# A change to a kernel

A Trainium2 kernel in raw Bass. Each change is traced through the code before it is run; then its result is given, and at the end why.

## The inputs

From the reference program:

~~~python
kernel_name = 'mk_lm_tower_d1_tok_ids768_r4_78b94b'
~~~

The reference program's inputs, by name, type and shape:

~~~text
x: int32 [16, 128]
mask_BS_i1_0: int32 [16, 128]
L0_tok_word_emb: float32 [50257, 192]
L0_tok_pos_emb: float32 [512, 192]
L0_tok_type_emb: float32 [2, 192]
L0_tok_ln_gamma: float32 [192]
L0_tok_ln_beta: float32 [192]
L0_attn_w_qkv: float32 [576, 192]
L0_attn_w_proj: float32 [192, 192]
L0_attn_b_proj: float32 [192]
L0_ffn_Wsc: float32 [192, 4]
L0_ffn_bsc: float32 [4]
L0_ffn_W1c: float32 [4, 192, 768]
L0_ffn_b1c: float32 [4, 768]
L0_ffn_W2c: float32 [4, 768, 192]
L0_ffn_b2c: float32 [4, 192]
L0_ffn_Wsu: float32 [192, 4]
L0_ffn_bsu: float32 [4]
L0_ffn_W1u: float32 [4, 192, 768]
L0_ffn_b1u: float32 [4, 768]
L0_ffn_W2u: float32 [4, 768, 192]
L0_ffn_b2u: float32 [4, 192]
~~~

## The kernel

This version passes the check below. Parts that the changes do not touch are left out, as marked.

~~~python
from contextlib import ExitStack
import concourse.bass as bass
from concourse import mybir
F32 = mybir.dt.float32
F16 = mybir.dt.float16
BF16 = mybir.dt.bfloat16
I32 = mybir.dt.int32
ALU = mybir.AluOpType
ACT = mybir.ActivationFunctionType
AX = mybir.AxisListType.X
ds = bass.ds
P = 128
SEQS = 16
NT = SEQS
N = NT * P
D = 192
D2 = D - P
DX = 2 * P
# ... lines 19 to 22 left out
QC = CH * P
F = 768
FC = F // P
E = 4
CAP = N // E
TC = NT + E - 1
TU = (N - CAP) // P + E - 1
TT = TC + TU
EPS = 1e-5
XS = 2.0 ** 11
QS = 2.0 ** 4
VS = 2.0 ** -3
# ... lines 35 to 55 stand in the diff
        def sem(name):
            return ctx.enter_context(nc.semaphore(name))
        ident = sb("ident", [P, P], F32)
        before = sb("before", [P, P], F16)
        ones = sb("ones", [P, P], F16)
# ... lines 61 to 63 left out
        minus_half = sb("minus_half", [P, 1], F32)
# ... lines 65 to 71 stand in the diff
        pos_sb = sb("pos_sb", [P, D], F32)
# ... lines 73 to 78 left out
        b1_sb = sb("b1_sb", [P, 2 * E, FC], F32)
        b2_sb = sb("b2_sb", [P, 2 * E, D], F32)
        AC = 2 * QC + D + D
        w_hi = sb("w_hi", [P, AC], F16)
        w_lo = sb("w_lo", [P, AC], F16)
# ... lines 84 to 91 stand in the diff
        h = sb("h", [P, 2, D], F32)
# ... lines 93 to 105 left out
        k_lo = sb("k_lo", [P, 2, QC], F16)
        v_sb = sb("v_sb", [P, 2, HEADS, HD + 1], F32)
        rawmax = sb("rawmax", [P, RG, CH], F32)
        negmax = sb("negmax", [P, RG, CH], F32)
# ... lines 110 to 118 stand in the diff
        R2 = NT * 2
# ... lines 120 to 128 left out
        oh = sb("oh", [P, R2, E], F16)
# ... lines 130 to 142 stand in the diff
        tiles_i = sb("tiles_i", [P, E], I32)
        ends = sb("ends", [P, 3, 2 * E], F32)
        ge = sb("ge", [P, TC, E - 1], F32)
        tile_e = sb("tile_e", [P, TC], F32)
# ... lines 147 to 157 left out
        st = stage[:, :, :].rearrange("p a n -> p (a n)")
        oh_s = st[:, 0:N // 2].bitcast(F16).rearrange("p (t s) -> p t s", t=NT)
        at0 = N // 2 + 3 * F
# ... lines 161 to 164 left out
        out_f = sb("out_f", [P, TC], F32)
        experts = sb("experts", [1, TT], I32)
        idx_in = sb("idx_in", [P, TT], I32)
        idx_out = sb("idx_out", [P, TT], I32)
# ... lines 169 to 188 stand in the diff
        s_warm = sem("s_warm")
# ... lines 190 to 208 left out
        s_r = sem("s_r")
# ... lines 210 to 225 stand in the diff
        def has_piece(i):
            return within(i, 4 * E)
# ... lines 228 to 253 stand in the diff
            sp.dma_start(ids_sb[:, :], ids).then_inc(s_ids, 16)
            sp.dma_start(types_sb[:, :], types).then_inc(s_emb, 16)
            sp.dma_start(wide(ty[:, :, :]), type_emb.broadcast_to([P, 2 * D])).then_inc(s_emb, 16)
            sp.dma_start(pos_sb[:, :], pos).then_inc(s_emb, 16)
            sp.dma_start(st[:, 0:AC], wqkvp[0]).then_inc(s_wqkv, 16)
            sp.dma_start(st[:, AC:2 * AC], wqkvp[1]).then_inc(s_wqkv, 16)
            sp.dma_start(gamma_sb[:, :], gamma.broadcast_to([P, D])).then_inc(s_small, 16)
# ... lines 261 to 271 left out
            def body(i, par):
                if has_piece(i + 1) and not (isinstance(i, int) and i < 0):
                    upto(sp, s_esplit, i)
                    load_piece(i + 1, 1 - par)
                if within(i - 2, NT):
                    b = i - 2
                    sp.wait_ge(s_h2, b + 1)
                    upto(sp, s_out0, 16 * b)
                    sp.dma_start(out[ds(b * P, P), :], h2[:, par, :]).then_inc(s_out0, 16)
                    sp.wait_ge(s_xn2, 2 * b + 2)
                    upto(sp, s_x, 16 * b)
# ... lines 283 to 303 stand in the diff
                               base=0, pattern=[[1, P]], channel_multiplier=-1).then_inc(s_const, 1)
            pool.wait_ge(s_const, 3)
            pool.memset(low_rows[P // 2:P, :], XS).then_inc(s_const, 1)
            pool.wait_ge(s_const, 4)
            pool.iota(low_heads_i[:, :], pattern=[[0, 1]], base=0, channel_multiplier=1).then_inc(s_const, 1)
            pool.wait_ge(s_emb, 16 * 3)
            pool.tensor_tensor(pos_sb[:, :], pos_sb[:, :], ty[:, 0, :], ALU.add).then_inc(s_pt, 1)
# ... lines 311 to 362 left out
            steps(pool, body)
            pool.iota(iota_s[:, :], pattern=[[1, P]], base=0, channel_multiplier=0,
                      allow_small_or_imprecise_dtypes=True).then_inc(s_const, 1)
            pool.iota(iota_t[:, :], pattern=[[1, TC]], base=0, channel_multiplier=0,
# ... lines 367 to 399 stand in the diff
            act_e.wait_ge(s_const, 5)
            act_e.activation(w_hi[:, :], st[:, 0:AC], ACT.Copy, scale=XS).then_inc(s_whi, 1)
            act_e.activation(w_tmp[:, :], st[:, AC:2 * AC], ACT.Copy, scale=low_rows[:, :]).then_inc(s_whi, 1)
            act_e.activation(q_low[0:1, 0:1], ident[0:1, 0:1], ACT.Exp).then_inc(s_warm, 1)
            act_e.wait_ge(s_warm, 1)
            act_e.wait_ge(s_dconst, 1)
            def body(i, par):
                def exps(r):
                    if within(i, NT):
                        act_e.wait_ge(s_nmax, 2 * i + r // 2 + 1)
                        upto(act_e, s_PT[r], i)
                        for c in range(CH):
                            ins = act_e.activation(probs[:, r, c, :], bank[:, r, c * P:(c + 1) * P], ACT.Exp,
                                                   bias=negmax[:, r, c:c + 1], scale=SCORE)
                        ins.then_inc(s_P[r], 1)
                def evac_pt(r):
                    if within(i, NT):
                        act_e.wait_ge(s_PT[r], i + 1)
                        upto(act_e, s_O, i)
                        act_e.activation(probs_t[:, r, :, :].rearrange("p c k -> p (c k)"),
                                         bank[:, r, 0:QC], ACT.Copy).then_inc(s_PTe[r], 1)
                if within(i - 4, NT):
                    act_e.wait_ge(s_X2, i - 3)
                    upto(act_e, s_VY, i + 1)
                    act_e.activation(x2t[:, :, :].rearrange("p a t -> p (a t)"), bank[:, X2_BANK, 0:DX],
# ... lines 425 to 437 stand in the diff
                    act_e.wait_ge(s_K, i + 2)
                    act_e.activation(k_hi[:, 1 - par, :], bank[:, T_BANK, 0:QC], ACT.Copy,
                                     scale=UN * QS).then_inc(s_khi, 1)
                exps(2)
                if within(i + 1, NT):
                    act_e.wait_ge(s_Q, i + 2)
                    upto(act_e, s_q, i + 1)
                    act_e.activation(q_low[:, :], bank[:, Q_BANK, 0:QC], ACT.Copy,
                                     scale=low_heads[:, :]).then_inc(s_qlow, 1)
# ... lines 447 to 450 left out
                if within(i + 2, NT + 3):
                    act_e.wait_ge(s_T, i + 3)
                    upto(act_e, s_VY, i + 2)
                    lo, hi = (0 if within(i + 2, NT) else DX), (2 * DX if within(i - 1, NT) else DX)
                    act_e.activation(t_hi[:, lo:hi], bank[:, T_BANK, lo:hi], ACT.Copy, scale=XS).then_inc(s_Thi, 1)
                evac_pt(3)
# ... lines 457 to 496 stand in the diff
            dve.wait_ge(s_const, 5)
# ... lines 498 to 501 left out
            dve.tensor_scalar(low_heads[:, :], low_heads_i[:, :], UN * QS / HD, None, ALU.mult).then_inc(s_dconst, 1)
# ... lines 503 to 515 left out
            def body(i, par):
# ... lines 517 to 578 left out
                if within(i - 2, NT):
# ... lines 580 to 582 left out
                    stt(out=h2[:, par, :], in0=bank[:, V_BANK, D:2 * D], scalar=UN / VS,
                        in1=wide(hb[:, ds((i - 2) % 4, 1), :]), op0=ALU.mult, op1=ALU.add).then_inc(s_h2, 1)
                if within(i - 4, NT):
                    dve.tensor_copy(wide(logits[:, ds(i - 4, 1), :]),
                                    bank[:, V_BANK, QC:QC + 2 * E]).then_inc(s_lg, 1)
                if within(i - 2, NT):
# ... lines 589 to 597 stand in the diff
                    bn_stats(0, we[:, 1 - par, :], s_word, 16 * (j + 2))
                if within(j, NT + 3):
                    dve.wait_ge(s_Thi, i + 3)
                    lo, hi = (0 if within(j, NT) else DX), (2 * DX if within(i - 1, NT) else DX)
                    stt(out=t_lo[:, lo:hi], in0=bank[:, T_BANK, lo:hi], scalar=XS, in1=t_hi[:, lo:hi],
                        op0=ALU.mult, op1=ALU.subtract).then_inc(s_Tlo, 1)
# ... lines 604 to 609 left out
            count = [1]
            def own(*written):
                for ins in written:
                    ins.then_inc(s_r, 1)
                count[0] += len(written)
                dve.wait_ge(s_r, count[0])
# ... lines 616 to 618 left out
            spread = lambda t, n: t.unsqueeze(2).broadcast_to([P, n, E])
            own(dve.tensor_tensor(logits[:, :, :], logits[:, :, :],
                                  br_sb[:, :].unsqueeze(1).broadcast_to([P, NT, 2 * E]), ALU.add))
            dve.tensor_reduce(top[:, :], by_router, AX, ALU.max).then_inc(s_rd, 1)
            dve.wait_ge(s_rd, NT + 1)
            own(dve.tensor_tensor(lg[:, :, :], by_router, spread(top[:, :], R2), ALU.subtract))
            dve.wait_ge(s_ex, 1)
            own(dve.tensor_reduce(den[:, :], ex[:, :, :], AX, ALU.add))
            own(dve.reciprocal(rec[:, :], den[:, :]))
# ... lines 628 to 634 stand in the diff
                dve.tensor_tensor(seen[:, 0, :], eq[:, :, 1], eq[:, :, 0], ALU.max),
                dve.reciprocal(pm_rec[:, :], pmax[:, :]))
            own(dve.tensor_tensor(oh[:, :, 2], eq[:, :, 2], seen[:, 0, :], ALU.is_gt),
                dve.tensor_tensor(seen[:, 1, :], eq[:, :, 2], seen[:, 0, :], ALU.max),
# ... lines 639 to 647 stand in the diff
            def route_in(u):
# ... lines 649 to 659 stand in the diff
                n_t, t0 = (TC, 0) if u == 0 else (TU, TC)
                dve.wait_ge(s_ohx, u + 1)
                own(dve.tensor_reduce(valid[:, :], ohx[:, 0:NT, :], AX, ALU.add))
                own(dve.tensor_tensor(tokv[:, :], token1[:, :], valid[:, :], ALU.mult),
                    dve.tensor_tensor(scv[:, :], scale_r[:, :, u], valid[:, :], ALU.mult))
                dve.wait_ge(s_pre, u + 1)
# ... lines 666 to 680 left out
            def route_one_hots(u):
                n_t = TC if u == 0 else TU
                own(dve.tensor_copy(slot_i[:, :], slot[:, :]))
                own(dve.tensor_scalar(slot_hi[:, :], slot_i[:, :], 7, None, ALU.logical_shift_right),
                    dve.tensor_scalar(slot_lo[:, :], slot_i[:, :], P - 1, None, ALU.bitwise_and))
                own(dve.tensor_copy(slot_hf[:, :], slot_hi[:, :]),
                    dve.tensor_copy(slot_lf[:, :], slot_lo[:, :]))
                own(dve.tensor_tensor(oh_t[:, :, 0:n_t], slot_hf[:, :].unsqueeze(2).broadcast_to([P, NT, n_t]),
                                      iota_t[:, 0:n_t].unsqueeze(1).broadcast_to([P, NT, n_t]), ALU.is_equal),
                    dve.tensor_tensor(oh_s[:, :, :], slot_lf[:, :].unsqueeze(2).broadcast_to([P, NT, P]),
                                      iota_s[:, :].unsqueeze(1).broadcast_to([P, NT, P]), ALU.is_equal))
                for a, value in enumerate((tokv, scv)):
                    ins = dve.tensor_tensor(oh_m[:, :, a, 0:n_t], oh_t[:, :, 0:n_t],
                                            value[:, :].unsqueeze(2).broadcast_to([P, NT, n_t]), ALU.mult)
                ins.then_inc(s_perm, 1)
            def route_out(u):
                n_t, t0 = (TC, 0) if u == 0 else (TU, TC)
                dve.wait_ge(s_inv, u + 1)
                own(dve.tensor_copy(inv[:, :, 0:n_t],
                                    bank[:, 7, 256:256 + 2 * n_t].rearrange("p (a t) -> p a t", a=2)))
                dve.tensor_scalar(idx_in[:, t0:t0 + n_t], inv[:, 0, 0:n_t], -1.0, 0.0, ALU.add,
                                  ALU.max).then_inc(s_route, 1)
                own(dve.tensor_scalar(empty[:, 0:n_t], inv[:, 0, 0:n_t], 0.0, float(2 * N), ALU.is_equal, ALU.mult),
                    dve.tensor_copy(slot_scale[:, t0:t0 + n_t], inv[:, 1, 0:n_t]))
                own(stt(out=out_f[:, 0:n_t], in0=inv[:, 0, 0:n_t], scalar=-1.0, in1=empty[:, 0:n_t],
                        op0=ALU.add, op1=ALU.add))
                dve.tensor_copy(idx_out[:, t0:t0 + n_t], out_f[:, 0:n_t]).then_inc(s_route_out, 1)
            route_in(0)
# ... lines 709 to 753 stand in the diff
            pe.wait_ge(s_wsplit, 2)
            def transposed(b, at, rows):
                pe.transpose(bank[:, b, at:at + P], rows[:, 0:P], ident[:, :])
                return pe.transpose(bank[:, b, at + P:at + DX], rows[:, P:DX], ident[:, :])
            def five(out_ap, terms):
                for n, (lhs, rhs) in enumerate(terms):
                    ins = pe.matmul(out_ap, lhs, rhs, start=(n == 0), stop=(n == 4))
                return ins
            def parts(col, n):
                return w_hi[:, col:col + n], w_lo[:, col:col + n], w_mix[:, col:col + n]
            def body(i, par):
# ... lines 765 to 870 left out
                weighted(2)
# ... lines 872 to 889 stand in the diff
                at = bank[:, 7, 256:256 + 2 * n_t].rearrange("p (a t) -> p a t", a=2)
# ... lines 891 to 953 stand in the diff
    import numpy as np
    import concourse.bacc as bacc
    from concourse import mybir as mb
# ... lines 957 to 973 left out
    wr = np.concatenate([a["L0_ffn_Wsc"], a["L0_ffn_Wsu"]], axis=1)
    laid["wr"] = halves(wr).transpose(1, 0, 2)
    laid["br"] = np.concatenate([a["L0_ffn_bsc"], a["L0_ffn_bsu"]])[None]
    w1 = np.concatenate([a["L0_ffn_W1c"], a["L0_ffn_W1u"]])
# ... lines 978 to 984 left out
    arrays, args = {}, []
    for name in _ORDER:
        arrays[f"in_{name}"] = np.ascontiguousarray(laid[name])
# ... lines 988 to 994 stand in the diff
    return got.reshape(SEQS, P, D)
~~~

## The check

Each version is built for the chip and then run in the instruction-level simulator with its race detector on. The run must end, and the outputs must be finite and agree with the reference within bounds. A version can fail by a data race, a semaphore race, a deadlock, NaN or inf, wrong values, a read of memory that it has not written, or a refusal by the build. The simulator fills memory that was never written with NaN and refuses most reads of bytes that still belong to an earlier tile.

## Change 1, to the kernel above

~~~diff
--- before.py
+++ after.py
@@ -35,21 +35,24 @@
 GS = 2.0 ** 6
 UN = 1.0 / (XS * XS)
 SCORE = HD ** -0.5 / (QS * QS)
-TIE = 2.0 ** -28
-LOWER = 1.0 - 2.0 ** -24
 WE = 2 * F + FC * D
+W1 = 3 * F
+W2 = FC * D
+EW = W1 + 2 * W2
+LEVELS = 7
+STEPS = 15
+AHEAD = 4
+GB = AHEAD + 2
+YB = 3
 def upto(engine, semaphore, count):
     if not isinstance(count, int) or count > 0:
         engine.wait_ge(semaphore, count)
-def stages(first, second, swapped):
-    for stage in ((second, first) if swapped else (first, second)):
-        stage()
 def clip(count, most):
     return min(count, most) if isinstance(count, int) else count
 def within(i, n):
     return not isinstance(i, int) or 0 <= i < n
 def build(nc, ids, types, word, pos, type_emb, gamma, beta, wqkvp, b_proj,
-          wr, br, wexp, b1, b2, xrows, prow_dram, out):
+          wr, br, wexp, b1, b2, xrows, out):
     with ExitStack() as ctx:
         def sb(name, shape, dt):
             return ctx.enter_context(nc.sbuf_tensor(name, shape, dt))
@@ -65,7 +68,7 @@
         iota_s = sb("iota_s", [P, P], F32)
         iota_t = sb("iota_t", [P, TC], F32)
         token1 = sb("token1", [P, NT], F32)
-        tie = sb("tie", [P, P], BF16)
+        iota_m = sb("iota_m", [P, STEPS], F32)
         ids_sb = sb("ids_sb", [P, NT], I32)
         types_sb = sb("types_sb", [P, NT], I32)
         types_f = sb("types_f", [P, NT], F32)
@@ -84,8 +87,8 @@
         w_mix = sb("w_mix", [P, AC], F16)
         w_tmp = sb("w_tmp", [P, AC], F16)
         stage = sb("stage", [P, 2, WE], F32)
-        e_hi = sb("e_hi", [P, 2 * E, WE], F16)
-        e_lo = sb("e_lo", [P, 2 * E, WE], F16)
+        e_w = sb("e_w", [P, 2 * E, EW], F16)
+        w1 = sb("w1", [P, 2, W1], F16)
         piece_cols = ((0, 2 * F), (2 * F, WE))
         we = sb("we", [P, 2, D], F32)
         hg = sb("hg", [P, D], F32)
@@ -110,9 +113,12 @@
         probs = sb("probs", [P, RG, CH, P], F32)
         probs_t = sb("probs_t", [P, RG, CH, P], F32)
         rden = sb("rden", [P, HEADS, 1], F32)
-        HS = F + 4 * DX + 3 * D
-        hs = sb("hs", [P, HS], F32)
-        h2 = hs[:, 0:2 * D].rearrange("p (a d) -> p a d", a=2)
+        h2 = sb("h2", [P, 2, D], F32)
+        xg = sb("xg", [P, GB, DX], F32)
+        xg_hi = sb("xg_hi", [P, 2, DX], F16)
+        xg_lo = sb("xg_lo", [P, 2, DX], F16)
+        yb = sb("yb", [P, D], F32)
+        y = sb("y", [P, YB, D], F32)
         xn2 = sb("xn2", [P, 2, DX], F32)
         x2t = sb("x2t", [P, 2, P], F32)
         logits = sb("logits", [P, NT, 2 * E], F32)
@@ -130,13 +136,16 @@
         pm_rec = sb("pm_rec", [P, R2], F32)
         scale = sb("scale", [P, R2], F32)
         pm_c = sb("pm_c", [P, NT], F32)
-        pmt = sb("pmt", [NT, P], F32)
-        prow = sb("prow", [P, N], F32)
-        crow = sb("crow", [P, N], F32)
-        pml = sb("pml", [NT, P], F32)
-        less = sb("less", [P, 2, N], F16)
-        rank4 = sb("rank4", [P, NT, E], F32)
-        rank = sb("rank", [P, NT], F32)
+        keys = sb("keys", [P, NT, E], F32)
+        cand = sb("cand", [P, 2, E, STEPS], F32)
+        passed = sb("passed", [P, 2, E, STEPS + 1], F32)
+        above = sb("above", [P, 2, NT, E * STEPS], F16)
+        over = sb("over", [P, NT, E], F16)
+        under = sb("under", [P, NT, E], F32)
+        same = sb("same", [P, NT, E], F32)
+        rkx = sb("rkx", [P, NT + 1, E], F16)
+        n_over = sb("n_over", [P, E], F32)
+        late = sb("late", [P, 3, NT, E], F32)
         dropped = sb("dropped", [P, NT], F32)
         ohx = sb("ohx", [P, NT + 1, E], F16)
         tot = sb("tot", [P, E], F32)
@@ -169,20 +178,16 @@
         slot_scale = sb("slot_scale", [P, TT], F32)
         act = st[:, N // 2:N // 2 + 2 * F].rearrange("p (a f) -> p a f", a=2)
         act_hi = st[:, N // 2 + 2 * F:N // 2 + 3 * F].bitcast(F16).rearrange("p (a f) -> p a f", a=2)
-        act_lo = hs[:, 0:F].bitcast(F16).rearrange("p (a f) -> p a f", a=2)
-        xg = hs[:, F:F + 2 * DX].rearrange("p (a d) -> p a d", a=2)
-        xg_hi = hs[:, F + 2 * DX:F + 3 * DX].bitcast(F16).rearrange("p (a d) -> p a d", a=2)
-        xg_lo = hs[:, F + 3 * DX:F + 4 * DX].bitcast(F16).rearrange("p (a d) -> p a d", a=2)
-        yb = hs[:, F + 4 * DX:F + 4 * DX + D]
-        y = hs[:, F + 4 * DX + D:F + 4 * DX + 3 * D].rearrange("p (a d) -> p a d", a=2)
+        at1 = at0 + 2 * NT * TC
+        act_lo = st[:, at1:at1 + F].bitcast(F16).rearrange("p (a f) -> p a f", a=2)
         bank = ctx.enter_context(nc.psum_tensor("bank", [P, 8, 512], F32))
         V_BANK, X2_BANK, T_BANK, Q_BANK = 4, 5, 6, 7
         s_ids, s_emb, s_small, s_wqkv, s_biases, s_b2 = sem("s_ids"), sem("s_emb"), sem("s_small"), sem("s_wqkv"), sem("s_biases"), sem("s_b2")
         s_exp = [sem("s_exp0"), sem("s_exp1")]
         s_word = sem("s_word")
         s_out0, s_x = sem("s_out0"), sem("s_x")
-        s_pm_st, s_pm_ld = [sem("s_pm_st0"), sem("s_pm_st1")], sem("s_pm_ld")
-        s_gather, s_scatter = sem("s_gather"), sem("s_scatter")
+        s_gather = [sem(f"s_gather{n}") for n in range(GB)]
+        s_scatter = [sem(f"s_scatter{n}") for n in range(YB)]
         s_const, s_pconst, s_types, s_pt = sem("s_const"), sem("s_pconst"), sem("s_types"), sem("s_pt")
         s_dconst = sem("s_dconst")
         s_whi, s_wsplit, s_ehi, s_esplit = sem("s_whi"), sem("s_wsplit"), sem("s_ehi"), sem("s_esplit")
@@ -210,16 +215,16 @@
         s_ex = sem("s_ex")
         s_ohx, s_pre, s_perm, s_inv = sem("s_ohx"), sem("s_pre"), sem("s_perm"), sem("s_inv")
         s_route, s_route_out = sem("s_route"), sem("s_route_out")
-        s_pmc, s_pmT, s_pmt, s_pml = sem("s_pmc"), sem("s_pmT"), sem("s_pmt"), sem("s_pml")
-        s_crow, s_lt, s_less, s_cnt = sem("s_crow"), sem("s_lt"), sem("s_less"), sem("s_cnt")
+        s_above, s_cnt = sem("s_above"), sem("s_cnt")
+        s_rkx, s_rank = sem("s_rkx"), sem("s_rank")
+        s_w1 = sem("s_w1")
         s_XT, s_xhi, s_xlo = sem("s_XT"), sem("s_xhi"), sem("s_xlo")
         s_H = [sem("s_H0"), sem("s_H1")]
         s_g = [sem("s_g0"), sem("s_g1")]
         s_ghi, s_glo = sem("s_ghi"), sem("s_glo")
         s_Y, s_yb, s_y = sem("s_Y"), sem("s_yb"), sem("s_y")
-        N_CONST = 8
+        N_CONST = 9
         wide = lambda t: t.rearrange("p t d -> p (t d)")
-        all_hi, all_lo = wide(e_hi[:, :, :]), wide(e_lo[:, :, :])
         def steps(engine, body):
             for i in range(-2, NT + 4):
                 body(i, i % 2)
@@ -228,26 +233,12 @@
         def piece_at(i, par, tensor):
             a, b = piece_cols[par]
             return tensor[:, ds((i - par) * (WE // 2) + a, b - a)]
-        def late(t):
-            return isinstance(t, int) and t in (0, TC - 1, TC)
-        def slot_steps(engine, body, after, looked_up=None):
-            def lookup(first, n):
-                return nc.values_load_multi_w_load_instructions(
-                    experts[0:1, ds(first, n)], engines=[looked_up], min_val=0, max_val=2 * E - 1,
-                    skip_runtime_bounds_check_because="a count of E - 1 comparisons, plus 0 or E")[1]
-            def one(t, **kw):
-                e = (None, None)
-                if looked_up and 0 <= t <= TT:
-                    if t in (0, TC):
-                        engine.wait_ge(s_route, 1 + (t == TC))
-                    first = max(t - 1, 0)
-                    found = lookup(first, min(t, TT - 1) - first + 1)
-                    e = (found[0] if t > 0 else None, found[-1] if t < TT else None)
-                body(t, t % 2, e, **kw)
-            for t in range(-2, TT + 2):
-                one(t, ranks=t < NT)
-                if t in after:
-                    after[t]()
+        def lookup(engine, found, first, n):
+            got = nc.values_load_multi_w_load_instructions(
+                experts[0:1, ds(first, n)], engines=[engine], min_val=0, max_val=2 * E - 1,
+                skip_runtime_bounds_check_because="a count of E - 1 comparisons, plus 0 or E")[1]
+            for m in range(n):
+                found[first + m] = got[m]
         block = ctx.enter_context(nc.Block())
         @block.sync
         def _(sp):
@@ -283,21 +274,13 @@
                     sp.dma_start(xrows[ds(b * P, P), :], xn2[:, par, :]).then_inc(s_x, 16)
             steps(sp, body)
             sp.dma_start(wide(b2_sb[:, :, :]), b2.broadcast_to([P, 2 * E * D])).then_inc(s_b2, 16)
-            for row, (source, ready) in enumerate(((pmt, s_pmt), (pml, s_pml))):
-                sp.wait_ge(ready, 1)
-                sp.dma_start(prow_dram[row].rearrange("(i p) -> i p", p=P), source[:, :]).then_inc(s_pm_st[row], 16)
-            for row, to in enumerate((prow, crow)):
-                sp.wait_ge(s_pm_st[row], 16)
-                sp.dma_start(to[:, :], prow_dram[row:row + 1].broadcast_to([P, N])).then_inc(s_pm_ld, 16)
-            sp.wait_ge(s_pm_ld, 32)
         @block.gpsimd
         def _(pool):
             pool.memset(minus_half[:, :], -0.5).then_inc(s_const, 1)
             pool.memset(ident[:, :], 0.0).then_inc(s_pconst, 1)
             pool.memset(ones[:, :], 1.0).then_inc(s_pconst, 1)
-            pool.memset(tie[:, :], 0.0).then_inc(s_pconst, 1)
             pool.memset(low_rows[:, :], 0.0).then_inc(s_pconst, 1)
-            pool.wait_ge(s_pconst, 4)
+            pool.wait_ge(s_pconst, 3)
             pool.affine_select(out=ident[:, :], in_=ident[:, :], compare_op=ALU.not_equal, fill=1.0,
                                base=0, pattern=[[-1, P]], channel_multiplier=1).then_inc(s_const, 1)
             pool.affine_select(out=before[:, :], in_=ones[:, :], compare_op=ALU.is_gt, fill=0.0,
@@ -367,33 +350,38 @@
                       allow_small_or_imprecise_dtypes=True).then_inc(s_const, 1)
             pool.iota(token1[:, :], pattern=[[P, NT]], base=1, channel_multiplier=1,
                       allow_small_or_imprecise_dtypes=True).then_inc(s_const, 1)
-            pool.affine_select(out=tie[:, :], in_=tie[:, :], compare_op=ALU.is_ge, fill=TIE,
-                               base=0, pattern=[[-1, P]], channel_multiplier=1).then_inc(s_dconst, 1)
+            pool.iota(iota_m[:, :], pattern=[[1, STEPS]], base=1, channel_multiplier=0,
+                      allow_small_or_imprecise_dtypes=True).then_inc(s_const, 1)
             pool.wait_ge(s_x, 16 * NT)
             pool.wait_ge(s_word, 16 * NT)
             pool.wait_ge(s_out0, 16 * NT)
-            def tiles(t, par, e, ranks=False):
-                g = t + 2
-                if within(g, TT):
-                    if isinstance(g, int) and g in (0, TC):
-                        pool.wait_ge(s_route, 1 + (g == TC))
-                    upto(pool, s_gather, 16 * g)
-                    upto(pool, s_XT, g - 1)
-                    pool.indirect_dma_start(
-                        out=xg[:, par, :], out_offset=None, in_=xrows,
-                        in_offset=bass.IndirectOffsetOnAxis(ap=idx_in[:, g:g + 1], axis=0)).then_inc(s_gather, 16)
-                o = t - 2
-                if within(o, TT):
-                    if isinstance(o, int) and o in (0, TC):
-                        pool.wait_ge(s_route_out, 1 + (o == TC))
-                    upto(pool, s_scatter, 16 * o)
-                    pool.wait_ge(s_y, o + 1)
-                    pool.indirect_dma_start(
-                        out=out, out_offset=bass.IndirectOffsetOnAxis(ap=idx_out[:, o:o + 1], axis=0),
-                        in_=y[:, par, :], in_offset=None, bounds_check=N - 1, oob_is_err=False,
-                        compute_op=ALU.add).then_inc(s_scatter, 16)
-            slot_steps(pool, tiles, {})
-            pool.wait_ge(s_scatter, 16 * TT)
+            def gather(g):
+                if g in (0, TC):
+                    pool.wait_ge(s_route, 1 + (g == TC))
+                upto(pool, s_XT, g - GB + 1)
+                pool.indirect_dma_start(
+                    out=xg[:, g % GB, :], out_offset=None, in_=xrows,
+                    in_offset=bass.IndirectOffsetOnAxis(ap=idx_in[:, g:g + 1], axis=0)).then_inc(s_gather[g % GB], 16)
+            def scatter(o):
+                if o in (0, TC):
+                    pool.wait_ge(s_route_out, 1 + (o == TC))
+                if o == TC:
+                    for n in range(YB):
+                        pool.wait_ge(s_scatter[n], 16 * len(range(n, TC, YB)))
+                pool.wait_ge(s_y, o + 1)
+                pool.indirect_dma_start(
+                    out=out, out_offset=bass.IndirectOffsetOnAxis(ap=idx_out[:, o:o + 1], axis=0),
+                    in_=y[:, o % YB, :], in_offset=None, bounds_check=N - 1, oob_is_err=False,
+                    compute_op=ALU.add).then_inc(s_scatter[o % YB], 16)
+            for g in range(AHEAD):
+                gather(g)
+            for t in range(TT + 2):
+                if t + AHEAD < TT:
+                    gather(t + AHEAD)
+                if t >= 2:
+                    scatter(t - 2)
+            for n in range(YB):
+                pool.wait_ge(s_scatter[n], 16 * len(range(n, TT, YB)))
         @block.scalar
         def _(act_e):
             act_e.wait_ge(s_wqkv, 32)
@@ -425,13 +413,15 @@
                                      ACT.Copy).then_inc(s_x2t, 1)
                 if has_piece(i):
                     act_e.wait_ge(s_exp[par], 8 * (i - par) + 16)
-                    to, (a, b) = piece_at(i, par, all_hi), piece_cols[par]
+                    x, (a, b) = i // 2, piece_cols[par]
                     if par == 0:
-                        act_e.activation(to[:, 0:F], stage[:, 1, 0:F], ACT.Copy, scale=XS)
-                        act_e.activation(to[:, F:2 * F], stage[:, 1, F:2 * F], ACT.Copy,
+                        act_e.activation(e_w[:, x, 0:F], stage[:, 1, 0:F], ACT.Copy, scale=XS)
+                        act_e.activation(e_w[:, x, W1:W1 + F], stage[:, 1, F:2 * F], ACT.Copy,
                                          scale=low_rows[:, :]).then_inc(s_ehi, 1)
                     else:
-                        act_e.activation(to, stage[:, 1, a:b], ACT.Copy, scale=XS).then_inc(s_ehi, 1)
+                        act_e.wait_ge(s_esplit, i)
+                        act_e.activation(e_w[:, x, W1:W1 + W2], stage[:, 1, a:b], ACT.Copy,
+                                         scale=XS).then_inc(s_ehi, 1)
                 exps(0)
                 exps(1)
                 if within(i + 1, NT):
@@ -457,40 +447,38 @@
             steps(act_e, body)
             act_e.wait_ge(s_r, 3)
             act_e.activation(ex[:, :, :], lg[:, :, :], ACT.Exp).then_inc(s_ex, 1)
-            act_e.wait_ge(s_pmT, 1)
-            act_e.activation(pmt[:, :], bank[0:NT, 2, 0:P], ACT.Copy).then_inc(s_pmt, 1)
             act_e.activation(q_low[0:1, 0:1], ident[0:1, 0:1], ACT.Gelu).then_inc(s_warm, 1)
             act_e.wait_ge(s_warm, 2)
-            def tiles(t, par, e, ranks=False):
-                def next_rows():
-                    if within(t + 1, TT):
-                        act_e.wait_ge(s_XT, t + 2)
-                        upto(act_e, s_H[1], t)
-                        act_e.activation(xg_hi[:, 1 - par, :], bank[:, 4, 0:DX], ACT.Copy, scale=XS).then_inc(s_xhi, 1)
-                def this_tile():
-                    if within(t - 2, TT):
-                        o = t - 2
-                        if isinstance(o, int) and o in (0, TC):
-                            act_e.wait_ge(s_route_out, 1 + (o == TC))
-                        act_e.wait_ge(s_yb, o + 1)
-                        upto(act_e, s_scatter, 16 * (o - 1))
-                        act_e.activation(y[:, par, :], yb[:, :], ACT.Copy, scale=slot_scale[:, ds(o, 1)]).then_inc(s_y, 1)
-                    if within(t, TT):
-                        upto(act_e, s_glo, t - 1)
-                        for half in range(2):
-                            act_e.wait_ge(s_H[half], t + 1)
-                            for f in range(half * 3, half * 3 + 3):
-                                ins = act_e.activation(
-                                    act[:, par, f * P:(f + 1) * P],
-                                    bank[:, 2 * par + half, (f % 3) * P:(f % 3 + 1) * P],
-                                    ACT.Gelu, bias=b1_sb[:, ds(e[1], 1), f:f + 1].rearrange("p a b -> p (a b)"),
-                                    scale=UN)
-                            ins.then_inc(s_g[half], 1)
-                        act_e.wait_ge(s_g[1], t + 1)
-                        upto(act_e, s_Y, t - 1)
-                        act_e.activation(act_hi[:, par, :], act[:, par, :], ACT.Copy, scale=GS).then_inc(s_ghi, 1)
-                stages(next_rows, this_tile, late(t))
-            slot_steps(act_e, tiles, {}, mybir.EngineType.Activation)
+            def rows_hi(t):
+                act_e.wait_ge(s_XT, t + 1)
+                upto(act_e, s_H[1], t - 1)
+                act_e.activation(xg_hi[:, t % 2, :], bank[:, 4, (t % 2) * DX:(t % 2 + 1) * DX], ACT.Copy,
+                                 scale=XS).then_inc(s_xhi, 1)
+            found = {}
+            act_e.wait_ge(s_route, 1)
+            lookup(mybir.EngineType.Activation, found, 0, 2)
+            rows_hi(0)
+            for t in range(TT):
+                par = t % 2
+                if t + 1 == TC - 1:
+                    act_e.wait_ge(s_route, 2)
+                if t + 2 < TT:
+                    lookup(mybir.EngineType.Activation, found, t + 2, 1)
+                if t + 1 < TT:
+                    rows_hi(t + 1)
+                upto(act_e, s_glo, t - 1)
+                for half in range(2):
+                    act_e.wait_ge(s_H[half], t + 1)
+                    for f in range(half * 3, half * 3 + 3):
+                        ins = act_e.activation(
+                            act[:, par, f * P:(f + 1) * P],
+                            bank[:, 2 * par + half, (f % 3) * P:(f % 3 + 1) * P],
+                            ACT.Gelu, bias=b1_sb[:, ds(found[t], 1), f:f + 1].rearrange("p a b -> p (a b)"),
+                            scale=UN)
+                    ins.then_inc(s_g[half], 1)
+                act_e.wait_ge(s_g[1], t + 1)
+                upto(act_e, s_Y, t - 1)
+                act_e.activation(act_hi[:, par, :], act[:, par, :], ACT.Copy, scale=GS).then_inc(s_ghi, 1)
         @block.vector
         def _(dve):
             stt = dve.scalar_tensor_tensor
@@ -589,9 +577,15 @@
                     bn_stats(2, h2[:, par, :], s_h2, i - 1)
                 if has_piece(i):
                     dve.wait_ge(s_ehi, i + 1)
-                    a, b = piece_cols[par]
-                    stt(out=piece_at(i, par, all_lo), in0=stage[:, 1, a:b], scalar=XS,
-                        in1=piece_at(i, par, all_hi), op0=ALU.mult, op1=ALU.subtract).then_inc(s_esplit, 1)
+                    x, (a, b) = i // 2, piece_cols[par]
+                    if par == 0:
+                        high = e_w[:, x, 0:2 * W1].rearrange("p (n f) -> p n f", n=2)[:, :, 0:F]
+                        stt(out=e_w[:, x, F:W1].rearrange("p (n f) -> p n f", n=2),
+                            in0=stage[:, 1, 0:2 * F].rearrange("p (n f) -> p n f", n=2), scalar=XS, in1=high,
+                            op0=ALU.mult, op1=ALU.subtract).then_inc(s_esplit, 1)
+                    else:
+                        stt(out=e_w[:, x, W1 + W2:EW], in0=stage[:, 1, a:b], scalar=XS, in1=e_w[:, x, W1:W1 + W2],
+                            op0=ALU.mult, op1=ALU.subtract).then_inc(s_esplit, 1)
                 if within(i - 2, NT):
                     bn_aggr(2, i - 1, s_xn2, 2 * (i - 2))
                 if within(j + 1, NT):
@@ -628,7 +622,6 @@
             own(dve.tensor_tensor(pr[:, :, :], ex[:, :, :], spread(rec[:, :], R2), ALU.mult))
             own(dve.tensor_reduce(pmax[:, :], pr[:, :, :], AX, ALU.max))
             common = pmax[:, :].rearrange("p (i r) -> p i r", r=2)[:, :, 0]
-            dve.tensor_copy(pm_c[:, :], common).then_inc(s_pmc, 1)
             own(dve.tensor_tensor(eq[:, :, :], pr[:, :, :], spread(pmax[:, :], R2), ALU.is_equal))
             own(dve.tensor_copy(oh[:, :, 0], eq[:, :, 0]),
                 dve.tensor_tensor(oh[:, :, 1], eq[:, :, 1], eq[:, :, 0], ALU.is_gt),
@@ -639,9 +632,8 @@
                 dve.tensor_tensor(scale[:, :], pmax[:, :], pm_rec[:, :], ALU.mult))
             own(dve.tensor_tensor(oh[:, :, 3], eq[:, :, 3], seen[:, 1, :], ALU.is_gt),
                 dve.memset(ohx[:, NT, :], 0.0),
+                dve.memset(passed[:, 0, :, STEPS], 0.0),
                 dve.memset(ends[:, :, 0:E], 0.0))
-            dve.wait_ge(s_pmt, 1)
-            dve.tensor_scalar(pml[:, :], pmt[:, :], LOWER, None, ALU.mult).then_inc(s_pml, 1)
             dve.wait_ge(s_const, N_CONST)
             oh_r = oh[:, :, :].rearrange("p (i r) e -> p i r e", r=2)
             scale_r = scale[:, :].rearrange("p (i r) -> p i r", r=2)
@@ -649,11 +641,12 @@
                 if u == 0:
                     dve.tensor_copy(ohx[:, 0:NT, :], oh_r[:, :, 0, :]).then_inc(s_ohx, 1)
                     return
-                dve.wait_ge(s_cnt, NT)
-                own(dve.tensor_tensor(rank4[:, :, :], bank[:, 6, 0:NT * E].rearrange("p (i e) -> p i e", e=E),
-                                      oh_r[:, :, 0, :], ALU.mult))
-                own(dve.tensor_reduce(rank[:, :], rank4[:, :, :], AX, ALU.add))
-                own(dve.tensor_scalar(dropped[:, :], rank[:, :], float(CAP), None, ALU.is_ge))
+                dve.wait_ge(s_rank, 1)
+                own(stt(out=late[:, 0, :, :], in0=bank[:, 7, 0:NT * E].rearrange("p (i e) -> p i e", e=E),
+                        scalar=float(CAP), in1=rkx[:, 0:NT, :], op0=ALU.is_ge, op1=ALU.mult),
+                    dve.tensor_tensor(late[:, 1, :, :], under[:, :, :], oh_r[:, :, 0, :], ALU.mult))
+                own(dve.tensor_tensor(late[:, 2, :, :], late[:, 0, :, :], late[:, 1, :, :], ALU.add))
+                own(dve.tensor_reduce(dropped[:, :], late[:, 2, :, :], AX, ALU.add))
                 dve.tensor_tensor(ohx[:, 0:NT, :], oh_r[:, :, 1, :], spread(dropped[:, :], NT),
                                   ALU.mult).then_inc(s_ohx, 1)
             def route_tiles(u):
@@ -709,45 +702,83 @@
             route_tiles(0)
             route_one_hots(0)
             route_out(0)
-            def tiles(t, par, e, ranks=False):
-                def next_rows():
-                    if within(t + 1, TT):
-                        dve.wait_ge(s_xhi, t + 2)
-                        stt(out=xg_lo[:, 1 - par, :], in0=bank[:, 4, 0:DX], scalar=XS, in1=xg_hi[:, 1 - par, :],
-                            op0=ALU.mult, op1=ALU.subtract).then_inc(s_xlo, 1)
-                def this_tile():
-                    if ranks and within(t, NT):
-                        if isinstance(t, int) and t == 0:
-                            dve.wait_ge(s_pm_ld, 32)
-                            dve.wait_ge(s_dconst, 2)
-                        block = ds(t * P, P)
-                        upto(dve, s_lt, t)
-                        dve.tensor_copy(crow[:, block], prow[:, block]).then_inc(s_crow, 1)
-                        upto(dve, s_cnt, t - 1)
-                        dve.wait_ge(s_crow, t + 1)
-                        dve.tensor_scalar(less[:, par, :], crow[:, :], pm_c[:, ds(t, 1)], None,
-                                          ALU.is_lt).then_inc(s_lt, 1)
-                        dve.wait_ge(s_lt, t + 1)
-                        stt(out=less[:, par, block], in0=prow[:, block], scalar=pm_c[:, ds(t, 1)],
-                            in1=tie[:, :], op0=ALU.subtract, op1=ALU.is_lt).then_inc(s_less, 1)
-                    if within(t - 1, TT):
-                        o = t - 1
-                        dve.wait_ge(s_Y, o + 1)
-                        upto(dve, s_y, o)
-                        stt(out=yb[:, :], in0=bank[:, 5, 0:D], scalar=1.0 / (XS * GS),
-                            in1=wide(b2_sb[:, ds(e[0], 1), :]), op0=ALU.mult, op1=ALU.add).then_inc(s_yb, 1)
-                    if within(t, TT):
-                        dve.wait_ge(s_ghi, t + 1)
-                        upto(dve, s_Y, t - 1)
-                        stt(out=act_lo[:, par, :], in0=act[:, par, :], scalar=GS, in1=act_hi[:, par, :],
-                            op0=ALU.mult, op1=ALU.subtract).then_inc(s_glo, 1)
-                stages(next_rows, this_tile, late(t))
-            def second_in():
-                route_in(1)
-                route_tiles(1)
+            def thresholds(level):
+                now, old = level % 2, (level - 1) % 2
+                if level > 0:
+                    dve.wait_ge(s_cnt, level)
+                    own(stt(out=passed[:, old, :, 0:STEPS],
+                            in0=bank[:, 6, 0:E * STEPS].rearrange("p (e m) -> p e m", e=E), scalar=float(CAP),
+                            in1=cand[:, old, :, :], op0=ALU.is_ge, op1=ALU.mult))
+                    own(dve.tensor_reduce(passed[:, now, :, STEPS], passed[:, old, :, :], AX, ALU.max))
+                if level < LEVELS:
+                    own(stt(out=cand[:, now, :, :], in0=iota_m[:, :].unsqueeze(1).broadcast_to([P, E, STEPS]),
+                            scalar=2.0 ** (-3 - 4 * level),
+                            in1=passed[:, now, :, STEPS:].broadcast_to([P, E, STEPS]), op0=ALU.mult, op1=ALU.add))
+                    dve.tensor_tensor(above[:, now, :, :].rearrange("p i (e m) -> p i e m", e=E),
+                                      keys[:, :, :].unsqueeze(3).broadcast_to([P, NT, E, STEPS]),
+                                      cand[:, now, :, :].unsqueeze(1).broadcast_to([P, NT, E, STEPS]),
+                                      ALU.is_ge).then_inc(s_above, 1)
+            def ranks_in():
+                limit = passed[:, LEVELS % 2, :, STEPS].unsqueeze(1).broadcast_to([P, NT, E])
+                own(dve.tensor_tensor(over[:, :, :], keys[:, :, :], limit, ALU.is_gt),
+                    dve.tensor_tensor(same[:, :, :], keys[:, :, :], limit, ALU.is_equal),
+                    dve.tensor_tensor(under[:, :, :], keys[:, :, :], limit, ALU.is_lt))
+                own(dve.tensor_reduce(n_over[:, :], over[:, :, :].rearrange("p i e -> p e i"), AX, ALU.add))
+                own(dve.tensor_copy(rkx[:, NT, :], n_over[:, :]))
+                dve.tensor_tensor(rkx[:, 0:NT, :], same[:, :, :], oh_r[:, :, 0, :], ALU.mult).then_inc(s_rkx, 1)
+            def copy_w1(t):
+                upto(dve, s_H[1], t - 1)
+                dve.tensor_copy(w1[:, t % 2, :], wide(e_w[:, ds(found[t], 1), 0:W1])).then_inc(s_w1, 1)
+            def rows_lo(t):
+                dve.wait_ge(s_xhi, t + 1)
+                stt(out=xg_lo[:, t % 2, :], in0=bank[:, 4, (t % 2) * DX:(t % 2 + 1) * DX], scalar=XS,
+                    in1=xg_hi[:, t % 2, :], op0=ALU.mult, op1=ALU.subtract).then_inc(s_xlo, 1)
+            def rows_out(o):
+                if o == TC:
+                    dve.wait_ge(s_route_out, 2)
+                dve.wait_ge(s_Y, o + 1)
+                upto(dve, s_y, o)
+                stt(out=yb[:, :], in0=bank[:, 5, (o % 2) * DX:(o % 2) * DX + D], scalar=1.0 / (XS * GS),
+                    in1=wide(b2_sb[:, ds(found[o], 1), :]), op0=ALU.mult, op1=ALU.add).then_inc(s_yb, 1)
+                if o >= YB:
+                    dve.wait_ge(s_scatter[o % YB], 16 * (o // YB))
+                dve.wait_ge(s_yb, o + 1)
+                dve.tensor_scalar(y[:, o % YB, :], yb[:, :], slot_scale[:, o:o + 1], None, ALU.mult).then_inc(s_y, 1)
             dve.wait_ge(s_b2, 16)
-            slot_steps(dve, tiles, {NT - 1: second_in, NT: lambda: route_one_hots(1), NT + 1: lambda: route_out(1)},
-                       mybir.EngineType.DVE)
+            found = {}
+            dve.wait_ge(s_route, 1)
+            lookup(mybir.EngineType.DVE, found, 0, 2)
+            copy_w1(0)
+            own(dve.tensor_tensor(keys[:, :, :], oh_r[:, :, 0, :], spread(common, NT), ALU.mult))
+            rows_lo(0)
+            for t in range(TT + 2):
+                if t + 2 < TT:
+                    if t + 2 == TC:
+                        dve.wait_ge(s_route, 2)
+                    lookup(mybir.EngineType.DVE, found, t + 2, 1)
+                if 0 <= t - 2:
+                    rows_out(t - 2)
+                if 0 <= t - 1 < TT:
+                    o = t - 1
+                    dve.wait_ge(s_ghi, o + 1)
+                    upto(dve, s_Y, o - 1)
+                    stt(out=act_lo[:, o % 2, :], in0=act[:, o % 2, :], scalar=GS, in1=act_hi[:, o % 2, :],
+                        op0=ALU.mult, op1=ALU.subtract).then_inc(s_glo, 1)
+                if t + 1 < TT:
+                    rows_lo(t + 1)
+                    copy_w1(t + 1)
+                if t <= LEVELS:
+                    thresholds(t)
+                if t == LEVELS:
+                    ranks_in()
+                if t == LEVELS + 1:
+                    route_in(1)
+                if t == LEVELS + 2:
+                    route_tiles(1)
+                if t == LEVELS + 3:
+                    route_one_hots(1)
+                if t == LEVELS + 4:
+                    route_out(1)
         @block.tensor
         def _(pe):
             pe.wait_ge(s_const, 5)
@@ -872,18 +903,15 @@
                 weighted(3)
             pe.wait_ge(s_biases, 16 * 3)
             steps(pe, body)
-            pe.wait_ge(s_pmc, 1)
-            pe.transpose(bank[0:NT, 2, 0:P], pm_c[:, :], ident[:, :]).then_inc(s_pmT, 1)
-            def counts(u):
-                pe.wait_ge(s_ohx, u + 1)
+            def counts(of, done):
                 at = bank[:, 7, 0:(NT + 1) * E]
-                pe.matmul(at, before[:, :], ohx[:, :, :].rearrange("p i e -> p (i e)"), start=True, stop=False)
+                pe.matmul(at, before[:, :], of[:, :, :].rearrange("p i e -> p (i e)"), start=True, stop=False)
                 for n in range(NT):
                     pe.matmul(bank[:, 7, (n + 1) * E:(NT + 1) * E], ones[:, :],
-                              ohx[:, n:n + 1, :].broadcast_to([P, NT - n, E]), start=False, stop=False,
+                              of[:, n:n + 1, :].broadcast_to([P, NT - n, E]), start=False, stop=False,
                               skip_group_check=True)
-                ins = pe.matmul(at, ones[:, :], ohx[:, NT:, :].broadcast_to([P, NT + 1, E]), start=False, stop=True)
-                ins.then_inc(s_pre, 1)
+                ins = pe.matmul(at, ones[:, :], of[:, NT:, :].broadcast_to([P, NT + 1, E]), start=False, stop=True)
+                ins.then_inc(done, 1)
             def invert(u):
                 n_t = TC if u == 0 else TU
                 pe.wait_ge(s_perm, u + 1)
@@ -891,63 +919,66 @@
                 for n in range(NT):
                     ins = pe.matmul(at, oh_s[:, n, :], oh_m[:, n, :, 0:n_t], start=(n == 0), stop=(n == NT - 1))
                 ins.then_inc(s_inv, 1)
-            counts(0)
+            pe.wait_ge(s_ohx, 1)
+            counts(ohx, s_pre)
             invert(0)
             pe.wait_ge(s_esplit, 4 * E)
             pe.wait_ge(s_route, 1)
-            pe.wait_ge(s_pmt, 1)
-            def tiles(t, par, e, ranks=False):
-                def next_rows():
-                    if within(t + 1, TT):
-                        pe.wait_ge(s_gather, 16 * (t + 2))
-                        upto(pe, s_xlo, t + 1)
-                        ins = transposed(4, 0, xg[:, 1 - par, :])
-                        ins.then_inc(s_XT, 1)
-                def this_tile():
-                    if within(t, TT):
-                        x0h, x1h = xg_hi[:, par, 0:P], xg_hi[:, par, P:DX]
-                        x0l, x1l = xg_lo[:, par, 0:P], xg_lo[:, par, P:DX]
-                        pe.wait_ge(s_xlo, t + 1)
-                        for half in range(2):
-                            upto(pe, s_g[half], t - 1)
-                            for f in range(3 * half, 3 * half + 3):
-                                def w(src, part, f=f):
-                                    return wide(src[:, ds(e[1], 1), part * F + f * P:part * F + (f + 1) * P])
-                                ins = five(bank[:, 2 * par + half, (f % 3) * P:(f % 3 + 1) * P],
-                                           ((w(e_hi, 0), x0h), (w(e_lo, 0), x0h), (w(e_hi, 0), x0l),
-                                            (w(e_lo, 1), x1h), (w(e_lo, 1), x1l)))
-                            ins.then_inc(s_H[half], 1)
-                    if ranks and within(t - 1, NT):
-                        b = t - 1
-                        first = isinstance(b, int) and b == 0
-                        pe.wait_ge(s_less, b + 1)
-                        for n in range(NT):
-                            ins = pe.matmul(bank[:, 6, n * E:(n + 1) * E], less[:, 1 - par, n * P:(n + 1) * P],
-                                            wide(oh[:, ds(2 * b, 1), :]), start=(first and n == 0), stop=False,
-                                            skip_group_check=True)
-                        ins.then_inc(s_cnt, 1)
-                    if within(t - 1, TT):
-                        o = t - 1
-                        pe.wait_ge(s_glo, o + 1)
-                        upto(pe, s_yb, o)
-                        for c in range(FC):
-                            ah, al = act_hi[:, 1 - par, c * P:(c + 1) * P], act_lo[:, 1 - par, c * P:(c + 1) * P]
-                            cols = slice(2 * F + c * D, 2 * F + (c + 1) * D)
-                            wh, wl = wide(e_hi[:, ds(e[0], 1), cols]), wide(e_lo[:, ds(e[0], 1), cols])
-                            pe.matmul(bank[:, 5, 0:D], ah, wh, start=(c == 0), stop=False)
-                            pe.matmul(bank[:, 5, 0:D], ah, wl, start=False, stop=False)
-                            ins = pe.matmul(bank[:, 5, 0:D], al, wh, start=False, stop=(c == FC - 1))
-                        ins.then_inc(s_Y, 1)
-                stages(next_rows, this_tile, late(t))
-            def last_rank():
-                b = NT - 1
-                pe.wait_ge(s_less, b + 1)
-                for n in range(NT):
-                    ins = pe.matmul(bank[:, 6, n * E:(n + 1) * E], less[:, b % 2, n * P:(n + 1) * P],
-                                    oh[:, 2 * b, :], start=False, stop=True, skip_group_check=True)
-                ins.then_inc(s_cnt, 1)
-                counts(1)
-            slot_steps(pe, tiles, {NT - 1: last_rank, NT + 1: lambda: invert(1)}, mybir.EngineType.PE)
+            def rows_t(t):
+                pe.wait_ge(s_gather[t % GB], 16 * (t // GB + 1))
+                upto(pe, s_xlo, t - 1)
+                ins = transposed(4, (t % 2) * DX, xg[:, t % GB, :])
+                ins.then_inc(s_XT, 1)
+            found = {}
+            lookup(mybir.EngineType.PE, found, 0, 2)
+            rows_t(0)
+            for t in range(TT + 1):
+                par = t % 2
+                if t + 2 < TT:
+                    if t + 2 == TC:
+                        pe.wait_ge(s_route, 2)
+                    lookup(mybir.EngineType.PE, found, t + 2, 1)
+                if t + 1 < TT:
+                    rows_t(t + 1)
+                if t < TT:
+                    x0h, x1h = xg_hi[:, par, 0:P], xg_hi[:, par, P:DX]
+                    x0l, x1l = xg_lo[:, par, 0:P], xg_lo[:, par, P:DX]
+                    pe.wait_ge(s_xlo, t + 1)
+                    pe.wait_ge(s_w1, t + 1)
+                    for half in range(2):
+                        upto(pe, s_g[half], t - 1)
+                        for f in range(3 * half, 3 * half + 3):
+                            hi, lo, mix = (w1[:, par, n * F + f * P:n * F + (f + 1) * P] for n in range(3))
+                            ins = five(bank[:, 2 * par + half, (f % 3) * P:(f % 3 + 1) * P],
+                                       ((hi, x0h), (lo, x0h), (hi, x0l), (mix, x1h), (mix, x1l)))
+                        ins.then_inc(s_H[half], 1)
+                if t < LEVELS:
+                    pe.wait_ge(s_above, t + 1)
+                    for n in range(NT):
+                        ins = pe.matmul(bank[:, 6, 0:E * STEPS], ones[:, :], above[:, t % 2, n, :],
+                                        start=(n == 0), stop=(n == NT - 1))
+                    ins.then_inc(s_cnt, 1)
+                if t == LEVELS:
+                    pe.wait_ge(s_rkx, 1)
+                    counts(rkx, s_rank)
+                if t == LEVELS + 1:
+                    pe.wait_ge(s_ohx, 2)
+                    counts(ohx, s_pre)
+                if t == LEVELS + 3:
+                    invert(1)
+                if 0 <= t - 1:
+                    o = t - 1
+                    pe.wait_ge(s_glo, o + 1)
+                    upto(pe, s_yb, o - 1)
+                    to = bank[:, 5, (o % 2) * DX:(o % 2) * DX + D]
+                    for c in range(FC):
+                        ah, al = act_hi[:, 1 - par, c * P:(c + 1) * P], act_lo[:, 1 - par, c * P:(c + 1) * P]
+                        wh, wl = (wide(e_w[:, ds(found[o], 1), W1 + n * W2 + c * D:W1 + n * W2 + (c + 1) * D])
+                                  for n in range(2))
+                        pe.matmul(to, ah, wh, start=(c == 0), stop=False)
+                        pe.matmul(to, ah, wl, start=False, stop=False)
+                        ins = pe.matmul(to, al, wh, start=False, stop=(c == FC - 1))
+                    ins.then_inc(s_Y, 1)
 _ORDER = ["ids", "types", "word", "pos", "type_emb", "gamma", "beta", "wqkvp", "b_proj", "wr", "br",
           "wexp", "b1", "b2"]
 def kernel(**inputs):
@@ -988,7 +1019,6 @@
         args.append(nc.dram_tensor(f"in_{name}", laid[name].shape, mb.dt.from_np(laid[name].dtype),
                                    kind="ExternalInput").ap())
     args.append(nc.dram_tensor("xrows", (N, DX), mb.dt.float32).ap())
-    args.append(nc.dram_tensor("prow_dram", (2, N), mb.dt.float32).ap())
     out = nc.dram_tensor("out_0", (N, D), mb.dt.float32, kind="ExternalOutput").ap()
     build(nc, *args, out)
     got = run(nc, [arrays], core_ids=[0]).results[0]["out_0"]
~~~

### Trace

1. The diff, hunk by hunk.
 - Constants: W1=2304, W2=1152, EW=4608, LEVELS=7, STEPS=15, GB=6, YB=3; `prow_dram` goes.
 - SBUF: `tie`, `e_hi`, `e_lo`, `hs` and the rank rows go; `iota_m`, `e_w`, `w1`, `keys`, `cand`, `passed`, `above`, `rkx`, `late` and separate `h2`, `xg`, `yb`, `y` come.
 - `act_lo` moves into `stage` at `at1`.
 - Semaphores: one per gather and scatter slot, `s_above`, `s_cnt`, `s_rkx`, `s_rank`, `s_w1`; N_CONST=9.
 - SP: row round trips go. Pool: constants change, gathers run ahead, scatters overlap.
 - ACT and DVE: the split into `e_w`; tile loops rewritten.
 - DVE: threshold search replaces the rank rows. PE: bank 4 and 5 halves alternate by DX; bank 6 holds counts, bank 7 `counts(rkx)`.

2. Sizes: N=2048, CAP=512, TC=19, TU=15, TT=34. Removed SBUF is 256+86016+9472+25920=121664 bytes per partition. Added is 60+73728+9216+12800+6648=102452, so space shrinks. `at1`=3328+608=3936, and `act_lo` ends at 4704 of 5376 words. Lines 161 to 164, which lay out `oh_t` and `oh_m`, are left out; whether they end by 3936 cannot be checked.

3. Constants. `s_pconst` gets ident, ones and low_rows, which is 3 and matches `wait_ge(s_pconst, 3)`. `s_const` gets five early, then `iota_s`, `iota_t`, `token1`, `iota_m`: 9. The removed `s_dconst` producer goes with its `wait_ge(s_dconst, 2)`.

4. Split, i=0: ACT writes `e_w` 0:768 and 2304:3072; DVE waits `s_ehi` 1, reads both through the two-row view of 4608 columns, writes 768:2304. At i=1 ACT overwrites 2304:3456 after `act_e.wait_ge(s_esplit, i)`, so not before DVE read it. Does `copy_w1(0)` on DVE read DVE's own last write without a wait? The last write below 2304 is piece 14. ACT at i=15 waits `s_esplit` 15 and then raises `s_ehi` to 16, which DVE waits on. That covers it; piece 15 writes above 2304.

5. Slots. `w1[t%2]` is rewritten after `upto(dve, s_H[1], t - 1)`, hence after tile t-2. `xg_hi` has the same count. `act_lo` waits `s_Y` o-1. `xg` slot g%6 waits `s_XT` g-5, i.e. tile g-6 transposed, which itself waited that slot's semaphore, so two gathers never share one in flight.

6. Scatters. `y[o%3]` waits `s_scatter[o % YB]` at 16*(o//3). At o=19 the waits are 7, 6, 6 times 16, summing to 19 scatters; at the end 12, 11, 11, summing to 34. Can three accumulates in flight lose a sum? The Trainium skill's DMA page warns that concurrent accumulates on the same bytes lose writes. Within one route each token has one slot; an empty slot gets an index of at least 2N-1, dropped by `bounds_check=N - 1`. The second route waits for all of the first. Bytes are disjoint; whether a detector counts the whole of `out` is not stated.

7. Threshold search. Level 0 candidates are m/8 above base 0, memset in an `own`. `above` is 0/1, and bank 6 sums 16 matmuls. DVE waits `s_cnt` level, keeps candidates with count at least 512, and takes the maximum with the old base. After seven levels the step is 2^-27. Keys of members are the maximum of four softmax values, at least 1/4, whose spacing is at least 2^-25; rounded candidates still visit every such value. The limit is therefore the 512th largest, or 0 when an expert has fewer.

8. Ties: `rkx` marks equal members; row NT holds per-partition `n_over`, summed by `ones`. Bank 7 gives n_over plus earlier ties, compared with CAP. Members below the limit drop through `under`. With limit 0, `same*oh` is zero and nothing drops. Counts in F16 are at most 16, exact.

9. Deadlock. DVE t=0 needs `s_XT` 2, from PE t=0 before PE waits `s_above` 1. DVE t=7 needs `s_cnt` 7 from PE t=6, then raises `s_rkx`, which PE t=7 awaits. DVE t=8 needs `s_rank` (PE t=7) and raises `s_ohx` 2 for PE t=8; `s_perm` 2 at t=10 feeds PE t=10; `route_out(1)` at t=11. Second-route lookups wait at t=17 and gather 19 at Pool t=15, both later. Pool scatter(t-2) needs `Y` from PE t-1, whose gathers are already issued. No cycle.

10. Bank 5. PE writes one half for tile o+1; can DVE still read the other for o? PE waits `s_glo` o+2, issued in DVE iteration o+2 after `rows_out(o)` and its `dve.wait_ge(s_yb, o + 1)`. That is ordered, so the looser `upto(pe, s_yb, o - 1)` does no harm. A later `start` clears bits, not data.

11. Bank 4. `rows_t(t+1)` waits only `s_xlo` t, so `rows_lo(t)` could read the other half of the same bank. The PSUM page makes same-bank, same-quadrant access by two engines an error. For PE iterations 0 to 8, `s_above`, `s_rkx` or `s_ohx` (and `s_perm` at 10) come from DVE after `rows_lo` of that iteration, so the next write is ordered. From PE iteration 11 on nothing does this: the last link is `s_glo`, after which DVE goes to `rows_lo(t)` while PE runs 18 matmuls and a register load before the transpose.

12. Bytes in step 11 are disjoint, and half reuse is ordered by `s_xlo`. An overlap in time needs `rows_lo`, 256 columns issued right after `s_glo`, to outlast the 18 matmuls of 192 columns, about 1.5 us at the warm rate. The VectorE page gives a PSUM read of 256 as (120+256)/0.96, about 0.4 us. The gap is not a guarantee, and a checker by bank alone would object.

13. Operand forms. The widest is `above`, with three free dimensions, within the three 3-D patterns if partitions are counted apart, as the SBUF page describes. Reductions of F16 go to F32. Each `stt` has at most one PSUM input.

14. Weighing: values, waits and slots close. Riskiest is bank 4 in step 11; its halves are closed by `upto(pe, s_xlo, t - 1)`, the bank only by distance. Next are the overlapping scatters, closed by distinct rows and the wait at `o == TC`. A pass is forecast, with a data race as the main alternative.

Verdict before the run: it passes the check (chance of passing: 64 in 100).

### Result

The version failed with a data race.

~~~text
PsumBankConflict: PSUM bank conflict (core 0): PE WRITE(bank) and the earlier Activation READ(bank) both use PSUM bank 4, partitions 0-31, and nothing orders them: the earlier instruction is Activation instruction #353 and engine PE is only synchronized with Activation instructions through #351.
Prior Instruction I-1816 : ACT Activation wait:S[s_XT]>=1 out=[dt.float16@xg_hi_set:[[512, 128], [1, 256]]] in=[dt.float32@bank_set+2048:[[4096, 128], [1, 256]], 0, 2048, 0] func=ActivationFunctionType.Copy  update:S[s_xhi]++1
Current Instruction I-7838 :  PE Matmult wait:S[s_gather1]>=16 out=[dt.float32@bank_set+2304:[[4096, 128], [1, 128]]] in=[dt.float32@ident_set:[[128, 128], [1, 128]], dt.float32@xg_set+256:[[1536, 128], [1, 128]]] start_tensor_calc=True stop_tensor_calc=True is_transpose=True tile_size=(128, 128) tile_position=(0, 0) 
~~~

## Trying a fix

Step 11 names the bank and the loose wait, but places the first exposure too late and at DVE's read. PE's write carries s_gather1>=16 and starts at 2304 = 2048 + 256: it is `rows_t(1)`, filling the second half of bank 4. The Activation read starts at 2048 after s_XT>=1: it is `rows_hi(0)`. In PE iteration 0, `rows_t(1)` precedes `s_above`, and the change's `upto(pe, s_xlo, t - 1)` asks for count 0, thus no wait. Separate halves still share a bank. A transpose must follow both reads of the previous tile, hence `s_xlo` t: `rows_lo(t - 1)` raises it after waiting for ACT's `s_xhi`. Separate banks are not available, since 0 to 3, 5, 6 and 7 are used in this loop. Bank 5 is ordered through `s_glo`.

~~~diff
--- before.py
+++ after.py
@@ -927,5 +927,5 @@
             def rows_t(t):
                 pe.wait_ge(s_gather[t % GB], 16 * (t // GB + 1))
-                upto(pe, s_xlo, t - 1)
+                upto(pe, s_xlo, t)
                 ins = transposed(4, (t % 2) * DX, xg[:, t % GB, :])
                 ins.then_inc(s_XT, 1)
~~~

The new wait orders each transpose after DVE's and ACT's reads of the previous tile, and so ACT's next read after DVE's last. It closes no cycle: PE iteration t already waits for `s_xlo` t + 1 before its first matmul, and `rows_lo(t)` needs only the transpose of the iteration before. No space or count changes. The main remaining risk is the overlapping accumulating scatters, whose rows are distinct but which a detector may judge by the whole tensor. Chance of passing: 76 in 100.

The patched version passed the check.

The passing run confirms that the one-line wait cures the bank 4 fault and that no other fault that the check reports was hidden behind it. It was not run on a chip. It gives up transposing the next tile while ACT or DVE reads this one; the alternating halves stay. The forecast's "`rows_lo(t)` needs only the transpose" is false: `rows_hi(t)` also has `upto(act_e, s_H[1], t - 1)`. That is a count from an earlier PE iteration, so no cycle arises.

## Why change 1 failed

The deciding rule is stated by the PSUM page of the Trainium skill and enforced by the check, as the message shows: order engines by bank and quadrant, not by address. The page measures TensorE write against ScalarE read as `PSUM_COLLISION` with wrong data, disjoint columns included, so on a chip where the two overlap, the error is raised and ACT's read can return wrong data. Before the change, `upto(pe, s_xlo, t + 1)` ahead of row t+1 gave the order.

The trace in hindsight. Step 11 found the bank and the missing order, but only from PE iteration 11, and against `rows_lo`. Its claim that for iterations 0 to 8 "the next write is ordered" holds for `rows_t(2)` to `rows_t(10)`. Iteration 9 has no such wait, so `rows_t(11)` in iteration 10 was already open, earlier than the step says. It never tried `rows_t(1)`, which PE issues in iteration 0 before any `s_above` wait, and ACT's read was not considered at all.

Step 12 then excused the open pair by durations, though it admitted "a checker by bank alone would object". The cited page's rule is by bank and quadrant, so that should have decided the forecast. Its count of 18 matmuls also does not apply to the reported pair: none stands between `rows_t(0)` and `rows_t(1)`. Step 14's claim that the waits close was therefore false, and it ranked timing above a missing order.

Step 10 closes: `s_glo` o+2 comes after `s_yb` o+1 on the DVE queue, so bank 5 is ordered with its looser wait, which the patched version keeps. Step 6's overlapping scatters also remain there, and the check accepted them. Step 7's range for member keys holds, since the largest of four softmax values is at least 1/4.

To carry over. When a change double-buffers within one PSUM bank and loosens a wait, check by bank and quadrant that a semaphore orders each engine pair, starting from the first trip where the wait vanishes; estimated durations are no order.
